# A change to a kernel

A Trainium2 kernel in raw Bass. Each change is traced through the code before it is run; then its result is given, and at the end why.

## The inputs

From the reference program:

~~~python
kernel_name = 'mk_adaln_d1_jaxref_r4_ee35c0'
~~~

The reference program's inputs, by name, type and shape:

~~~text
L0_attn_x: float32 [2, 2048, 256]
L0_attn_Wq: float32 [256, 1024]
L0_attn_Wk: float32 [256, 1024]
L0_attn_Wv: float32 [256, 1024]
L0_attn_Wo: float32 [1024, 256]
L0_ffn_g1: float32 [256]
L0_ffn_g2: float32 [256]
L0_ffn_Wq: float32 [256, 256]
L0_ffn_Wkc: float32 [64, 256]
L0_ffn_Wvc: float32 [64, 256]
L0_ffn_Wo: float32 [256, 256]
L0_ffn_Wr: float32 [8, 256]
L0_ffn_expert_bias: float32 [8]
L0_ffn_sW1: float32 [256, 256]
L0_ffn_sW2: float32 [256, 256]
L0_ffn_sW3: float32 [256, 256]
L0_ffn_eW1: float32 [8, 256, 256]
L0_ffn_eW2: float32 [8, 256, 256]
L0_ffn_eW3: float32 [8, 256, 256]
L0_c: float32 [2, 256]
L0_wmod: float32 [256, 1536]
~~~

## The kernel

This version passes the check below. Parts that the changes do not touch are left out, as marked.

~~~python
from contextlib import ExitStack
import concourse.bass as bass
from concourse import mybir
ALU = mybir.AluOpType
ACT = mybir.ActivationFunctionType
AX = mybir.AxisListType
F32 = mybir.dt.float32
F32R = mybir.dt.float32r
BF16 = mybir.dt.bfloat16
P = 128
D = 256
KD = D // P
NB = 2
SEQ = 2048
TOK = NB * SEQ
CH = 512
CT = CH // P
NC = SEQ // CH
NG = NB * NC
NT = SEQ // P
EPS_LN = 1e-5
EPS_RMS = 1e-6
H1 = 16
DH = 64
WIN = 64
HP = H1 // 2
KW = WIN + P
SW = 2 * P
NEG = -3.0e38
H2 = 4
KT = SEQ // P
NE = 8
FF = 256
KF = FF // P
NBLK = 40
START = 1
def begin_counts(nc, sems):
    for s in sems:
        nc.tensor.sem_inc(s, START)
    nc.all_engine_barrier()
class PhaseSemaphores:
    def __init__(self, nc):
        self.nc, self.taken = nc, []
    def __enter__(self):
        return self
    def take(self, name):
        self.taken.append(self.nc.alloc_semaphore(name))
        return self.taken[-1]
    def __exit__(self, *failure):
        if failure[0] is None:
            self.nc.all_engine_barrier()
            self.nc.clear_and_free_semaphores(self.taken)
            self.nc.all_engine_barrier()
def modulation_rows(nc, sems, block_name, ctx, A, rows, row, plus_one, on_vector):
    sb = lambda n, s, d: ctx.enter_context(nc.sbuf_tensor(block_name + n, s, d))
    c_raw = sb("c_raw", [P, KD, NB], F32)
    c_silu = sb("c_silu", [P, KD, NB], F32)
    c_wide = sb("c_wide", [P, KD, NB, P], F32)
    wmod = sb("wmod", [P, KD, len(rows), D], F32)
    ps = [ctx.enter_context(nc.psum_tensor(f"{block_name}mod_ps{i}", [P, 512], F32)) for i in range(2)]
    s_in, s_silu, s_wide, s_mm, s_out, s_late = (
        sems.take(block_name + n) for n in ("mod_in", "mod_silu", "mod_wide", "mod_mm", "mod_out", "mod_late"))
    first = NB * on_vector
    def load(sp):
        sp.dma_start(c_raw[:], A["cT"]).then_inc(s_in, 16)
        for j, row in enumerate(rows):
            sp.dma_start(wmod[:, :, j, :], A["wmod"][:, :, row, :]).then_inc(s_in, 16)
    def scalar(act):
        act.wait_ge(s_in, 16 * (1 + len(rows)))
        nc.scalar.activation(c_silu[:], c_raw[:], ACT.Silu).then_inc(s_silu, 1)
    def scalar_rows(act):
        for n in range(first, NB * len(rows)):
            j, b = n // NB, n % NB
            act.wait_ge(s_mm, n + 1)
            nc.scalar.activation(row(j, b), ps[n % 2][:, 0:D], ACT.Copy, bias=1.0 if plus_one[j] else 0.0).then_inc(s_late, 1)
    def tensor(pe):
        pe.wait_ge(s_wide, 1)
        n = 0
        for j in range(len(rows)):
            for b in range(NB):
                if 2 <= n < first + 2:
                    pe.wait_ge(s_out, n - 1)
                elif n >= 2:
                    pe.wait_ge(s_late, n - 1 - first)
                for k in range(KD):
                    mm = nc.tensor.matmul(ps[n % 2][:, 0:D], c_wide[:, k, b, :], wmod[:, k, j, :],
                                          start=(k == 0), stop=(k == KD - 1))
                mm.then_inc(s_mm, 1)
                n += 1
    def vector(dve):
        dve.wait_ge(s_silu, 1)
        nc.vector.tensor_copy(c_wide[:].rearrange("p k b m -> p (k b) m"),
                              c_silu[:].rearrange("p k (b o) -> p (k b) o", o=1).to_broadcast([P, KD * NB, P])
                              ).then_inc(s_wide, 1)
        n = 0
        for j in range(on_vector):
            for b in range(NB):
                dve.wait_ge(s_mm, n + 1)
                add = 1.0 if plus_one[j] else 0.0
                nc.vector.tensor_scalar(row(j, b), ps[n % 2][:, 0:D], add, None, ALU.add).then_inc(s_out, 1)
                n += 1
    return load, scalar, scalar_rows, tensor, vector, (s_out, first), (s_late, NB * len(rows) - first)
def floor_gate(nc, dve, gate, size, s_g, on=None):
    v = on or nc.vector
    v.tensor_scalar(size, gate, -1.0, 0.25, ALU.mult, ALU.max).then_inc(s_g, 1)
    dve.wait_ge(s_g, 1)
    v.tensor_tensor(size, size, gate, ALU.max).then_inc(s_g, 1)
    dve.wait_ge(s_g, 2)
    v.tensor_scalar(gate, gate, 0.0, 2.0, ALU.is_ge, ALU.mult).then_inc(s_g, 1)
    dve.wait_ge(s_g, 3)
    v.tensor_scalar(gate, gate, -1.0, None, ALU.add).then_inc(s_g, 1)
    dve.wait_ge(s_g, 4)
    v.tensor_tensor(gate, gate, size, ALU.mult).then_inc(s_g, 1)
def newton_rsqrt(nc, dve, root, var, scratch, wait, done):
    nc.vector.tensor_tensor(scratch, root, root, ALU.mult).then_inc(done, 1)
    wait(1)
    nc.vector.scalar_tensor_tensor(out=scratch, in0=var, scalar=-0.5, in1=scratch, op0=ALU.mult, op1=ALU.mult).then_inc(done, 1)
    wait(2)
# ... lines 119 to 731 left out
        for drams, raw, hi, lo in sources:
            nc.scalar.copy(hi, raw).then_inc(s_hi, 1)
    def vector(dve):
        for i, (drams, raw, hi, lo) in enumerate(sources):
            dve.wait_ge(s_hi, i + 1)
            nc.vector.tensor_tensor(lo, raw, hi.bitcast(F32), ALU.subtract).then_inc(s_lo, 1)
    return load, scalar, vector
def make_ident(nc, pool, ident, s_id):
    nc.gpsimd.memset(ident[:], 0.0).then_inc(s_id, 1)
    pool.wait_ge(s_id, 1)
    nc.gpsimd.affine_select(out=ident[:], in_=ident[:], compare_op=ALU.not_equal, fill=1.0, base=0,
                            pattern=[[-1, P]], channel_multiplier=1).then_inc(s_id, 1)
def latent_attention(nc, sems, A, x1, x2, sum_squares, mv):
    with ExitStack() as ctx:
        sb = lambda n, s, d: ctx.enter_context(nc.sbuf_tensor("la_" + n, s, d))
        wq = [sb(f"wq{s}", [P, KD, H2, P], F32R) for s in ("hi", "lo")]
        wk = [sb(f"wk{s}", [P, KD, P], F32R) for s in ("hi", "lo")]
        wv = [sb(f"wv{s}", [P, KD, D], F32R) for s in ("hi", "lo")]
        wo = [sb(f"wo{s}", [P, H2, D], F32R) for s in ("hi", "lo")]
        ident = sb("ident", [P, P], F32)
        bc = sb("bc", [P, 2, NB, D], F32)
        g1 = sb("g1", [P, D], F32)
        stats = sb("stats", [P, CT, 6], F32)
        rstd, var, newton = (sb(n, [P, TOK // P], F32) for n in ("rstd", "var", "newton"))
        ms, rrms, newton2 = (sb(n, [P, CT], F32) for n in ("ms", "rrms", "newton2"))
        square = sb("square", [P, D], F32)
        xa = sb("xa", [P, CT, D], F32)
        nxT = [sb(f"nxT{s}", [P, KD, CH], F32R) for s in ("hi", "lo")]
        q_st = sb("q_st", [P, H2, SEQ], F32R)
        kk = [sb(f"k{s}", [P, SEQ], F32R) for s in ("hi", "lo")]
        v_st = sb("v_st", [P, KT, P], F32R)
        q_now = sb("q_now", [P, H2, P], F32R)
        prob = sb("prob", [P, H2, SEQ], F32)
        HALF = SEQ // 2
        nmax = sb("nmax", [P, H2, 2], F32)
        nall = sb("nall", [P, H2], F32)
        rsum = sb("rsum", [P, H2, 2], F32)
        level = sb("level", [P, H2, 2], F32)
        part = sb("part", [P, H2, 2], F32)
        rtot = sb("rtot", [P, H2], F32)
        rinv = sb("rinv", [P, H2], F32)
        pT = [sb(f"pT{s}", [P, KT, 2, P], F32R) for s in ("hi", "lo")]
        oT = [sb(f"oT{s}", [P, H2, P], F32R) for s in ("hi", "lo")]
        b_s = ctx.enter_context(nc.psum_tensor("la_b_s", [P, 4, 512], F32))
        b_t = [ctx.enter_context(nc.psum_tensor(f"la_b_t{i}", [P, 512], F32)) for i in range(2)]
        b_o = ctx.enter_context(nc.psum_tensor("la_b_o", [P, 512], F32))
        b_y = ctx.enter_context(nc.psum_tensor("la_b_y", [P, 512], F32))
        PREP = dict(nx=CT, nT=KD, nhi=KD, nlo=KD, qp=H2, qhi=H2, qlo=H2, kp=1, khi=1, klo=1, vp=2, vhi=2, vlo=2)
        TILE = dict(qn=H2, s=2 * H2, mxp=2 * H2, nm=H2, exp=2 * H2, lev=H2, pt=H2, rt=H2, rc=H2, pn=2 * H2, t=4 * H2, thi=4 * H2,
                    tlo=4 * H2, pv=8, ohi=2, olo=2, y=1, res=1, sqr=1)
        S = {n: sems.take("la_" + n) for n in [*PREP, *TILE, "carrier"]}
        begin_counts(nc, [S[n] for n in (*PREP, *TILE)])
        block = ctx.enter_context(nc.Block())
        nothing = lambda *a: None
        zeros = sb("zeros", [P, D], F32)
        s_zero, s_clear = sems.take("la_zero"), sems.take("la_clear")
        flat = lambda w: [x[:].rearrange("p a b -> p (a b)") for x in w]
        flat4 = lambda w: [x[:].rearrange("p a b c -> p (a b c)") for x in w]
        raw = [prob[:, 0, 0:1024], prob[:, 1, 0:256], prob[:, 1, 512:1024], prob[:, 2, 0:1024]]
        parts = list(zip(raw, (flat4(wq), flat(wk), flat(wv), flat(wo))))
        s_x = [sems.take(f"la_x{g}") for g in range(NG)]
        s_w = [sems.take(f"la_w{i}") for i in range(4)]
        L = {n: sems.take("la1_" + n) for n in
             "rows g1 id wh wl bn ag var sd rs nwt xn h sq ms sd2 rs2 nwt2".split()}
        def of_tile(g, t):
            return x2[:, g * CT + t, :]
        def token_parts(g, s):
            if g % 2 == 0:
                return nxT[s]
            return pT[s][:, 0:KD * CH // (2 * P), :, :].rearrange("p a h n -> p (a h n)").rearrange("p (k n) -> p k n", k=KD)
        @block.sync
        def _(sp):
            sp.dma_start(x2[:, 0:CT, :], x1[:, 0:CT, :]).then_inc(s_x[0], 16)
            sp.dma_start(bc[:], A["rows"][:, 0:2, :, :]).then_inc(L["rows"], 16)
            sp.dma_start(g1[:], A["g1"].to_broadcast([P, D])).then_inc(L["g1"], 16)
            sp.dma_start(raw[0], A["wq2"]).then_inc(s_w[0], 16)
            sp.dma_start(raw[1], A["wk2"]).then_inc(s_w[1], 16)
            sp.dma_start(raw[2], A["wv2"]).then_inc(s_w[2], 16)
            for half in range(2):
                sp.dma_start(raw[3][DH * half:DH * half + DH, :], A["wo2"]).then_inc(s_w[3], 16)
            for g in range(1, NG):
                sp.dma_start(x2[:, g * CT:(g + 1) * CT, :], x1[:, g * CT:(g + 1) * CT, :]).then_inc(s_x[g], 16)
            sp.wait_ge(s_zero, 1)
            EACH = 8
            for rows in A["x_sorted"]:
                for j in range(0, NBLK, EACH):
                    sp.dma_start(rows.rearrange("(j p) d -> p j d", p=P)[:, j:j + EACH, :],
                                 zeros[:].rearrange("p (o d) -> p o d", o=1).to_broadcast([P, EACH, D])).then_inc(s_clear, 16)
            sp.wait_ge(s_clear, 16 * (NB * NBLK // EACH))
        def phases(eng, prep, tile, drain):
            for b in range(NB):
                def tiles_need(name, n, apart=False):
                    if name in PREP:
                        eng.wait_ge(S[name], START + b * (NC * PREP[name]) + (NC * PREP[name] if n is None else max(n, 0)))
                    else:
                        eng.wait_ge(S[name], START + b * (NT * TILE[name]) + max(n, 0))
                    if apart or eng is nc.sync:
                        eng.sem_inc(S["carrier"], 1)
                for c in range(NC):
                    def need(name, n, apart=False):
                        g = b * NC + c
                        if name in PREP:
                            eng.wait_ge(S[name], START + g * PREP[name] + max(n, 0))
                        else:
                            eng.wait_ge(S[name], START + b * (NT * TILE[name]))
                        if apart or eng is nc.sync:
                            eng.sem_inc(S["carrier"], 1)
                    prep(need, b, c)
                tile(lambda name, n, apart=False: tiles_need(name, n, apart), b, 0, True)
                with eng.Fori(1, NT) as n:
                    def later(name, k, apart=False):
                        if name in PREP:
                            eng.wait_ge(S[name], START + (b + 1) * (NC * PREP[name]))
                        else:
                            eng.wait_ge(S[name], START + (b * NT + n) * TILE[name] + k)
                        if apart or eng is nc.sync:
                            eng.sem_inc(S["carrier"], 1)
                    tile(later, b, n, False)
                drain(lambda name, k, apart=False: tiles_need(name, NT * TILE[name] + k, apart), b)
        @block.gpsimd
        def _(pool):
            make_ident(nc, pool, ident, L["id"])
            nc.gpsimd.memset(zeros[:], 0.0).then_inc(s_zero, 1)
            def tile(need, b, n, first):
                for h in range(H2):
                    if first:
                        need("qlo", None, apart=True)
                    need("s", 2 * (h - H2) + 2, apart=True)
                    nc.gpsimd.tensor_copy(q_now[:, h, :], q_st[:, h, bass.ds(n * P, P)]).then_inc(S["qn"], 1)
                    if h == 0 and not first:
                        normalise(need, -1, H2 - 1)
                for m in range(H2 - 1):
                    normalise(need, m, m)
            def normalise(need, m, h):
                need("lev", m + 1, apart=True)
                nc.gpsimd.tensor_tensor(part[:, h, :], rsum[:, h, :], level[:, h, :], ALU.mult).then_inc(S["pt"], 1)
                need("pt", m + 1, apart=True)
                nc.gpsimd.tensor_tensor(rtot[:, h:h + 1], part[:, h, 0:1], part[:, h, 1:2], ALU.add).then_inc(S["rt"], 1)
                need("rc", m + 1, apart=True)
                for j in range(2):
                    p = prob[:, h, HALF * j:HALF * j + HALF]
                    nc.gpsimd.tensor_scalar(p, p, rinv[:, h:h + 1], level[:, h, j:j + 1], ALU.mult, ALU.mult).then_inc(S["pn"], 1)
            phases(pool, nothing, tile, lambda need, b: normalise(need, -1, H2 - 1))
        @block.scalar
        def _(act):
            def root(part, tiles):
                act.wait_ge(L["var"], part + 1)
                nc.scalar.activation(rstd[:, tiles], var[:, tiles], ACT.Sqrt).then_inc(L["sd"], 1)
            def squares(g):
                for t in range(CT):
                    act.wait_ge(L["h"], g * CT + t + 1)
                    if g * CT + t:
                        act.wait_ge(L["sq"], g * CT + t)
                    nc.scalar.activation(square[:], of_tile(g, t), ACT.Square, accum_out=ms[:, t:t + 1]).then_inc(L["sq"], 1)
            def root_mean(g):
                act.wait_ge(L["ms"], g + 1)
                nc.scalar.activation(rrms[:], ms[:], ACT.Sqrt).then_inc(L["sd2"], 1)
            def begin():
                root(0, slice(0, TOK // P - CT))
                for i, (src, (hi, lo)) in enumerate(parts):
                    if i == 3:
                        squares(0)
                        root_mean(0)
                        tokens_hi(0)
                    act.wait_ge(s_w[i], 16 if i < 3 else 32)
                    nc.scalar.copy(hi, src).then_inc(L["wh"], 1)
                squares(1)
# ... lines 899 to 943 left out
            def tile(need, b, n, first):
# ... lines 945 to 967 left out
                if not first:
                    residual_squares(need, b * NT + n - 1)
# ... lines 970 to 974 left out
            def drain(need, b):
# ... lines 976 to 981 left out
                residual_squares(need, b * NT + NT - 1)
# ... lines 983 to 985 left out
        def _(dve):
# ... lines 987 to 1094 left out
            def add_y(need, b, n):
                need("y", 0)
                at = x2[:, bass.ds(b * NT + n, 1), :].rearrange("p o d -> p (o d)")
# ... lines 1098 to 1129 left out
            def drain(need, b):
# ... lines 1131 to 1137 left out
                add_y(need, b, NT - 1)
# ... lines 1139 to 1244 left out
                    if before:
                        transposes(need, m - 1, h + 1, 0, False)
                    scores(need, m + 1, m + 1, 1, False)
                    if before:
                        transposes(need, m - 1, h + 1, 1, False)
                    if m == 2 and not first:
                        out_proj(need)
                    if before:
                        transposes(need, m - 1, h + 1, 2, False)
                        pv(need, (m - 2) // 2, 0)
                        transposes(need, m - 1, h + 1, 3, False)
                        pv(need, (m - 2) // 2, 1)
            def drain(need, b):
                for m in range(3):
                    if m % 2 == 0:
                        pv(need, (m - 4) // 2, 2)
                        pv(need, (m - 4) // 2, 3)
                    if m < 2:
                        for j in range(4):
                            transposes(need, m - 2, m - 2 + H2, j, False)
                    if m == 1:
                        pv(need, -1, 0)
                        pv(need, -1, 1)
                out_proj(need)
            phases(pe, prep, tile, drain)
def experts(nc, sems, A, x1, x2, ms, out):
    TT = TOK // P
    with ExitStack() as ctx:
        sb = lambda n, s, d: ctx.enter_context(nc.sbuf_tensor("ex_" + n, s, d))
        wx = [sb(f"wx{s}", [P, NE + 1, 3 * KD, FF], F32R) for s in ("hi", "lo")]
        xa = sb("xa", [P, TT, D], F32)
        bc = sb("bc", [P, 1, NB, D], F32)
        ident = sb("ident", [P, P], F32)
        g2 = sb("g2", [P, D], F32)
        bias = sb("bias", [P, NE], F32)
        rank = sb("rank", [P, NE], F32)
        wr = [sb(f"wr{s}", [P, KD, NE], F32R) for s in ("hi", "lo")]
        rrms = sb("rrms", [P, TT], F32)
        before = sb("before", [P, P], BF16)
        ones = sb("ones", [P, P], BF16)
        upto = sb("upto", [P, NE, NE], BF16)
        filled = sb("filled", [P, NT], BF16)
        number = sb("number", [P, NBLK], BF16)
        arena = sb("arena", [P, 12, D], F32)
        staged = lambda i: arena[:, 6 * (i % 2):6 * (i % 2) + 6, :]
        s_w = [sems.take(f"ex_w{e}") for e in range(2)]
        lg = sb("lg", [P, TT, NE], F32)
        lg2 = sb("lg2", [P, TT, NE], F32)
        pick = [sb(f"pick{i}", [P, TT, NE], F32) for i in range(2)]
        taken = sb("taken", [P, TT, NE], BF16)
        top = [sb(f"top{i}", [P, TT], F32) for i in range(5)]
        raw, newton = lg[:, 0:KD, :].rearrange("p k e -> p (k e)"), top[0]
        each = lg[:].rearrange("p (h t) e -> p h e t", h=NB)
        blocks = sb("blocks", [P, NB, NE], F32)
        ends = sb("ends", [P, NB, NE], F32)
        first = sb("first", [P, NB, NE], F32)
        row = sb("row", [P, 2, TT], mybir.dt.uint32)
        owner = sb("owner", [P, NBLK, NE], BF16)
        table_f = sb("table_f", [P, NB, NBLK], F32)
        table = sb("table", [P, NB, NBLK], mybir.dt.int32)
        XR, YR, GR, OR = 4, 3, 8, 5
        xs, ys, res = arena[:, 0:XR, :], arena[:, XR:XR + YR, :], arena[:, XR + YR:XR + YR + OR, :]
        xT = [sb(f"xT{s}", [P, 2, KD, P], F32R) for s in ("hi", "lo")]
        sil = sb("sil", [P, 2, FF], F32)
        hid = sb("hid", [P, 2, FF], F32)
        hT = [sb(f"hT{s}", [P, 2, KF, P], F32R) for s in ("hi", "lo")]
        back = xa[:, 0:2 * GR, :].rearrange("p (r k) d -> p r k d", k=2)
        bank = lambda n: ctx.enter_context(nc.psum_tensor("ex_" + n, [P, 512], F32))
        b_x, b_gu, b_h = ([bank(f"{n}{i}") for i in range(2)] for n in ("b_x", "b_gu", "b_h"))
        b_y, b_d = bank("b_y"), bank("b_d")
        x_sorted, y_sorted = A["x_sorted"], A["y_sorted"]
        rows_of = lambda dram, j: dram[j // NBLK][j % NBLK * P:j % NBLK * P + P, :]
        S = {n: sems.take("ex_" + n) for n in
             ("nx xT xhi xlo lgm gu sil hm t2 hhi hlo y ya yd whi wlo step exp cum place table back0 back1 back2 back3 done").split()}
        s_xs = [sems.take(f"ex_xs{i}") for i in range(XR)]
        s_ys = [sems.take(f"ex_ys{i}") for i in range(YR)]
        s_back = [sems.take(f"ex_g{i}") for i in range(GR)]
        s_res = [sems.take(f"ex_res{i}") for i in range(OR)]
        s_out = [sems.take(f"ex_out{i}") for i in range(OR)]
        AHEAD = 2
        s_put = [sems.take(f"ex_put{i}") for i in range(AHEAD)]
        L = {n: sems.take("ex1_" + n) for n in "id con wr wrh wrl bias g2 row ms root rs nwt".split()}
        block = ctx.enter_context(nc.Block())
        SHARED0, SPARSE0, SPARSE1, SHARED1 = 0, NT, NT + NBLK, NT + 2 * NBLK
        ITEMS = 2 * NT + 2 * NBLK
        def tile_of(n):
            return n if n < SPARSE0 else (n - SHARED1 + NT if n >= SHARED1 else None)
        def block_of(n):
            return n - SPARSE0 if tile_of(n) is None else None
        def shared_before(n):
            return min(n, NT) + max(n - SHARED1, 0)
        def at_least(eng, name, n):
            if n > 0:
                eng.wait_ge(S[name], n)
        def y_taken(eng, n):
            if n < 0:
                return
            if tile_of(n) is None:
                eng.wait_ge(S["ya"], block_of(n) + 1)
            else:
                eng.wait_ge(S["yd"], shared_before(n + 1))
        COMBINE = {SPARSE1 + 5 + 2 * t: t for t in range(NT)}
        COMBINE.update({SHARED1 + 4 + t: NT + t for t in range(NT)})
        LAST = ITEMS + 5
        @block.sync
        def _(sp):
            def load(j):
                if j % NBLK == 0:
                    for i in range(AHEAD):
                        sp.wait_ge(s_put[i], 16 * (j // NBLK + 1) * 2 * NT // AHEAD)
                at_least(sp, "xT", TT + SPARSE0 + j - XR + 1 if j >= XR else 0)
                sp.dma_start(xs[:, j % XR, :], rows_of(x_sorted, j)).then_inc(s_xs[j % XR], 16)
            def store(j):
                sp.wait_ge(S["ya"], j + 1)
                sp.dma_start(rows_of(y_sorted, j), ys[:, j % YR, :]).then_inc(s_ys[j % YR], 16)
            def load_residual(t):
                if t >= OR:
                    sp.wait_ge(s_out[t % OR], 16 * (t // OR))
                sp.dma_start(res[:, t % OR, :], x1[:, t, :]).then_inc(s_res[t % OR], 16)
            def store_out(t):
                sp.wait_ge(S["done"], 4 * t + 4)
                sp.dma_start(out[:, t, :], res[:, t % OR, :]).then_inc(s_out[t % OR], 16)
            sp.dma_start(g2[:], A["g2"].to_broadcast([P, D])).then_inc(L["g2"], 16)
            sp.dma_start(raw, A["wr8"]).then_inc(L["wr"], 16)
            sp.dma_start(staged(0), A["experts"][:, NE, :, :]).then_inc(s_w[0], 16)
            sp.dma_start(staged(1), A["experts"][:, 0, :, :]).then_inc(s_w[1], 16)
            sp.dma_start(bias[:], A["bias"].to_broadcast([P, NE])).then_inc(L["bias"], 16)
            sp.dma_start(bc[:], A["rows"][:, 2:3, :, :]).then_inc(L["row"], 16)
            for i in range(2, NE + 1):
                sp.wait_ge(S["wlo"], i - 1)
                sp.dma_start(staged(i), A["experts"][:, i - 1, :, :]).then_inc(s_w[i % 2], 16)
            sp.wait_ge(S["wlo"], NE + 1)
            for j in range(2 * NBLK):
                load(j)
                if j >= 7:
                    store(j - 7)
                if j >= NBLK + 1 and (j - NBLK - 1) % 2 == 0 and (j - NBLK - 1) // 2 < NT:
                    t = (j - NBLK - 1) // 2
                    if t >= 5:
                        store_out(t - 5)
                    load_residual(t) if t < OR else None
                    if t >= 5:
                        load_residual(t - 5 + OR)
            for j in range(2 * NBLK - 7, 2 * NBLK):
                store(j)
            for t in range(NT - 5, TT):
                store_out(t)
                if t + OR < TT:
                    load_residual(t + OR)
            for i in range(OR):
                sp.wait_ge(s_out[i], 16 * ((TT - 1 - i) // OR + 1))
        @block.scalar
        def _(act):
            def split(i):
                act.wait_ge(s_w[i % 2], 16 * (i // 2 + 1))
                nc.scalar.copy(wx[0][:, (i - 1) % (NE + 1), :, :], staged(i)).then_inc(S["whi"], 1)
            def x_hi(xi):
                at_least(act, "xT", xi + 1)
                if 2 <= xi < TT + 2:
                    at_least(act, "lgm", xi - 1)
                at_least(act, "gu", xi - 1 - TT)
                nc.scalar.copy(xT[0][:, xi % 2, :, :].rearrange("p k n -> p (k n)"), b_x[xi % 2][:, 0:D]).then_inc(S["xhi"], 1)
            def silu(n):
                at_least(act, "gu", n + 1)
                at_least(act, "hm", n - 1)
                nc.scalar.activation(sil[:, n % 2, :], b_gu[n % 2][:, 0:FF], ACT.Silu).then_inc(S["sil"], 1)
            def h_hi(n):
                at_least(act, "t2", n + 1)
                at_least(act, "y", n - 1)
                nc.scalar.copy(hT[0][:, n % 2, :, :].rearrange("p k n -> p (k n)"), b_h[n % 2][:, 0:FF]).then_inc(S["hhi"], 1)
            def y_out(n):
                j = block_of(n)
                at_least(act, "y", n + 1)
                if j >= YR:
                    act.wait_ge(s_ys[j % YR], 16 * (j // YR))
                nc.scalar.copy(ys[:, j % YR, :], b_y[:, 0:D]).then_inc(S["ya"], 1)
            def exponentials(j):
                act.wait_ge(S["step"], (3, 19)[j])
                a = (lg2[:].rearrange("p t e -> p (t e)"), top[2][:])[j]
                nc.scalar.activation(a, a, ACT.Exp).then_inc(S["exp"], 1)
            act.wait_ge(L["ms"], 1)
            nc.scalar.activation(rrms[:], ms[:], ACT.Sqrt).then_inc(L["root"], 1)
            act.wait_ge(L["wr"], 16)
            nc.scalar.copy(wr[0][:].rearrange("p k n -> p (k n)"), raw).then_inc(L["wrh"], 1)
            split(0)
            for t in range(TT):
                x_hi(t)
                if t % 4 == 3:
                    split(t // 4 + 1)
            x_hi(TT)
            exponentials(0)
            for n in range(ITEMS + 3):
                if n >= 3 and block_of(n - 3) is not None:
                    y_out(n - 3)
                if n + 1 < ITEMS:
                    x_hi(TT + n + 1)
                if n < ITEMS:
                    silu(n)
                if n == 6:
                    exponentials(1)
                if 1 <= n <= ITEMS:
                    h_hi(n - 1)
        @block.gpsimd
        def _(pool):
            make_ident(nc, pool, ident, L["id"])
            for e in range(NE):
                nc.gpsimd.memset(rank[:, e:e + 1], float(NE - e)).then_inc(L["con"], 1)
            for k in range(NT):
                nc.gpsimd.memset(filled[:, k:k + 1], float(P * k)).then_inc(L["con"], 1)
            for j in range(NBLK):
                nc.gpsimd.memset(number[:, j:j + 1], float(j)).then_inc(L["con"], 1)
            CONST = NE + NT + NBLK
            nc.gpsimd.memset(ones[:], 1.0).then_inc(L["con"], 1)
            nc.gpsimd.memset(before[:], 1.0).then_inc(L["con"], 1)
            nc.gpsimd.memset(upto[:], 1.0).then_inc(L["con"], 1)
            pool.wait_ge(L["con"], CONST + 3)
            nc.gpsimd.affine_select(out=before[:], in_=before[:], compare_op=ALU.is_ge, fill=0.0, base=-1,
                                    pattern=[[1, P]], channel_multiplier=-1).then_inc(L["con"], 1)
            nc.gpsimd.affine_select(out=upto[:], in_=upto[:], compare_op=ALU.is_ge, fill=0.0, base=0,
                                    pattern=[[1, NE], [-1, NE]], channel_multiplier=0).then_inc(L["con"], 1)
            for e in range(NE):
                pool.wait_ge(S["whi"], e + 2)
                nc.gpsimd.tensor_tensor(wx[1][:, e, :, :], staged(e + 1), wx[0][:, e, :, :].bitcast(F32),
                                        ALU.subtract).then_inc(S["wlo"], 1)
            def scatter(h):
                for t in range(h * NT, h * NT + NT):
                    for k in range(2):
                        i = 2 * t + k
                        if i >= AHEAD:
                            pool.wait_ge(s_put[i % AHEAD], 16 * (i // AHEAD))
                        nc.gpsimd.indirect_dma_start(x_sorted[h], bass.IndirectOffsetOnAxis(row[:, k, t:t + 1], 0),
                                                     xa[:, t, :], None).then_inc(s_put[i % AHEAD], 16)
            def gather(h):
                for i in range(YR):
                    last = (h + 1) * NBLK - 1
                    pool.wait_ge(s_ys[i], 16 * ((last - i) // YR + 1))
                for t in range(h * NT, h * NT + NT):
                    if t >= GR:
                        pool.wait_ge(S["done"], 4 * (t - GR) + 4)
                    for k in range(2):
                        nc.gpsimd.indirect_dma_start(back[:, t % GR, k, :], None, y_sorted[h],
                                                     bass.IndirectOffsetOnAxis(row[:, k, t:t + 1], 0)).then_inc(s_back[t % GR], 16)
            pool.wait_ge(S["place"], 2)
            scatter(0)
            scatter(1)
            for i in range(AHEAD):
                pool.wait_ge(s_put[i], 16 * 2 * TT // AHEAD)
            pool.wait_ge(S["xT"], TT + NT)
            gather(0)
            gather(1)
        @block.vector
        def _(dve):
            v = nc.vector
            def nx(t):
                v.scalar_tensor_tensor(out=xa[:, t, :], in0=x2[:, t, :], scalar=rrms[:, t:t + 1], in1=g2[:],
                                       op0=ALU.mult, op1=ALU.mult).then_inc(S["nx"], 1)
            def x_lo(xi):
                at_least(dve, "xhi", xi + 1)
                v.tensor_tensor(xT[1][:, xi % 2, :, :].rearrange("p k n -> p (k n)"), b_x[xi % 2][:, 0:D],
                                xT[0][:, xi % 2, :, :].rearrange("p k n -> p (k n)").bitcast(F32), ALU.subtract).then_inc(S["xlo"], 1)
            def hidden(n):
                at_least(dve, "sil", n + 1)
                at_least(dve, "t2", n - 1)
                v.tensor_tensor(hid[:, n % 2, :], b_gu[n % 2][:, FF:2 * FF], sil[:, n % 2, :], ALU.mult).then_inc(S["hm"], 1)
            def h_lo(n):
                at_least(dve, "hhi", n + 1)
                v.tensor_tensor(hT[1][:, n % 2, :, :].rearrange("p k n -> p (k n)"), b_h[n % 2][:, 0:FF],
                                hT[0][:, n % 2, :, :].rearrange("p k n -> p (k n)").bitcast(F32), ALU.subtract).then_inc(S["hlo"], 1)
            def add_shared(n):
                t = tile_of(n)
                at_least(dve, "y", n + 1)
                at_least(dve, "nx", t + 1)
                v.tensor_tensor(x2[:, t, :], b_y[:, 0:D], x2[:, t, :], ALU.add).then_inc(S["yd"], 1)
            at = [0]
            def step(x):
                at[0] += 1
                x.then_inc(S["step"], 1)
                dve.wait_ge(S["step"], at[0])
            wide = lambda a: a.rearrange("p (t o) -> p t o", o=1).to_broadcast([P, TT, NE])
            ranks = rank[:].rearrange("p (o e) -> p o e", o=1).to_broadcast([P, TT, NE])
            def logits():
                dve.wait_ge(L["con"], NE + NT + NBLK + 5)
                dve.wait_ge(L["bias"], 16)
                dve.wait_ge(S["lgm"], TT)
                step(v.tensor_tensor(lg[:], b_d[:, 0:TT * NE].rearrange("p (t e) -> p t e", e=NE),
                                     bias[:].rearrange("p (o e) -> p o e", o=1).to_broadcast([P, TT, NE]), ALU.add))
                step(v.tensor_reduce(top[0][:], lg[:], AX.X, ALU.max))
                step(v.tensor_tensor(lg2[:], lg[:], wide(top[0][:]), ALU.subtract))
            def probabilities():
                dve.wait_ge(S["exp"], 1)
                step(v.tensor_reduce(top[0][:], lg2[:], AX.X, ALU.add))
                step(v.reciprocal(top[0][:], top[0][:]))
                step(v.tensor_tensor(lg[:], lg2[:], wide(top[0][:]), ALU.mult))
            def best(i):
                step(v.tensor_reduce(top[i][:], lg[:], AX.X, ALU.max))
                step(v.tensor_tensor(pick[i][:], lg[:], wide(top[i][:]), ALU.is_equal))
                step(v.tensor_tensor(pick[i][:], pick[i][:], ranks, ALU.mult))
                step(v.tensor_reduce(top[4][:], pick[i][:], AX.X, ALU.max))
                step(v.tensor_tensor(pick[i][:], pick[i][:], wide(top[4][:]), ALU.is_equal))
            def without_best():
                step(v.scalar_tensor_tensor(out=lg[:], in0=pick[0][:], scalar=-4.0, in1=lg[:], op0=ALU.mult, op1=ALU.add))
            def both():
                step(v.tensor_tensor(taken[:], pick[0][:], pick[1][:], ALU.add))
                assert at[0] == 18, at
                step(v.tensor_tensor(top[2][:], top[1][:], top[0][:], ALU.subtract))
            def regions():
                dve.wait_ge(S["cum"], 1)
                total = b_d[:, 0:NB * NE].rearrange("p (h e o) -> p h e o", h=NB, o=1)
                for h in range(NB):
                    step(v.tensor_tensor(each[:, h, :, :], total[:, h, :, :].to_broadcast([P, NE, NT]),
                                         filled[:].rearrange("p (o k) -> p o k", o=1).to_broadcast([P, NE, NT]), ALU.is_gt))
                step(v.tensor_reduce(blocks[:], each, AX.X, ALU.add))
                for h in range(NB):
# ... lines 1558 to 1562 left out
            def places():
                place = lg2[:].rearrange("p (h t) e -> p h t e", h=NB)
                inside = b_d[:, 256:512].rearrange("p (h t e) -> p h t e", h=NB, e=NE)
                for h in range(NB):
                    step(v.tensor_tensor(place[:, h, :, :], inside[:, h, :, :], first[:, h:h + 1, :].to_broadcast([P, NT, NE]), ALU.add))
# ... lines 1568 to 1571 left out
            def owners():
                for h in range(NB):
                    step(v.tensor_tensor(owner[:], number[:].rearrange("p (j o) -> p j o", o=1).to_broadcast([P, NBLK, NE]),
                                         ends[:, h:h + 1, :].to_broadcast([P, NBLK, NE]), ALU.is_ge))
# ... lines 1576 to 1582 left out
            def combine(t):
                h, r = t // NT, t % GR
# ... lines 1585 to 1616 left out
            for n in range(LAST + NT):
# ... lines 1618 to 1643 left out
        def _(pe):
# ... lines 1645 to 1667 left out
            def counts():
# ... lines 1669 to 1673 left out
                for h in range(NB):
                    for t in range(NT - 1):
                        nc.tensor.matmul(cum[:, h, t + 1:, :], ones[:], O[:, h, t:t + 1, :].to_broadcast([P, NT - 1 - t, NE]),
                                         start=False, stop=(t == NT - 2), skip_group_check=True)
                for h in range(NB):
                    for t in range(NT):
                        x = nc.tensor.matmul(b_d[:, NE * h:NE * h + NE], ones[:], O[:, h, t, :], start=False, stop=(t == NT - 1),
# ... lines 1681 to 1685 left out
            def find(j):
                if j == 0:
                    pe.wait_ge(S["table"], 1)
                which[j] = pe.value_load(table[0:1, j // NBLK, j % NBLK:j % NBLK + 1], min_val=0, max_val=NE - 1)
# ... lines 1690 to 1694 left out
            def gate_up(n):
                at_least(pe, "xlo", TT + n + 1)
                at_least(pe, "hm", n - 1)
                if n in (0, SPARSE0):
# ... lines 1699 to 1763 left out
def program(nc, x, arrays, out):
    A = arrays
    x1 = nc.dram_tensor("x1_scratch", [P, TOK // P, D], F32).ap()
    A["x_sorted"], A["y_sorted"] = ([nc.dram_tensor(f"{n}{h}", [NBLK * P, D], F32).ap() for h in range(NB)]
# ... lines 1768 to 1794 left out
~~~

## The check

Each version is built for the chip and then run in the instruction-level simulator with its race detector on. The run must end, and the outputs must be finite and agree with the reference within bounds. A version can fail by a data race, a semaphore race, a deadlock, NaN or inf, wrong values, a read of memory that it has not written, or a refusal by the build. The simulator fills memory that was never written with NaN and refuses most reads of bytes that still belong to an earlier tile. The race detector takes semaphore waits and drains, with what follows from them, as order. Queue order serves between TensorE's matmuls and transposes, except in the row-tile case below; on another engine it does not order a compute instruction's write after an earlier compute instruction's read, whatever the distance. It also counts as data races, when nothing orders them, two engines on one PSUM bank and 32-partition quadrant, reads included; two matmuls from different row tiles of one tiling mode into one bank and quadrant; and two Pool instructions in which different Q7 cores both read or both write the same 16 partitions, the cores being counted from each operand's start partition. A wait on an engine's compute instruction covers its earlier compute instructions. Most reads of SBUF or PSUM bytes last written under another tensor's name are refused, padding included.

## Change 1, to the kernel above

~~~diff
--- before.py
+++ after.py
@@ -1470,8 +1470,6 @@
                 for t in range(h * NT, h * NT + NT):
                     for k in range(2):
                         i = 2 * t + k
-                        if i >= AHEAD:
-                            pool.wait_ge(s_put[i % AHEAD], 16 * (i // AHEAD))
                         nc.gpsimd.indirect_dma_start(x_sorted[h], bass.IndirectOffsetOnAxis(row[:, k, t:t + 1], 0),
                                                      xa[:, t, :], None).then_inc(s_put[i % AHEAD], 16)
             def gather(h):
~~~

### Trace

1. The diff has one hunk, inside `scatter(h)` on the Pool queue. It deletes `if i >= AHEAD:` and `pool.wait_ge(s_put[i % AHEAD], 16 * (i // AHEAD))`. The places touched are the two semaphores `s_put[0]` and `s_put[1]`, the DRAM tensors `x_sorted[0]` and `x_sorted[1]`, the SBUF source `xa`, and the index tensor `row`. No shape, operand or increment changes.

2. Counts. NT = 16, TT = 4096 / 128 = 32, AHEAD = 2. `scatter(0)` runs t = 0..15, so i = 0..31. `scatter(1)` runs t = 16..31, so i = 32..63. Even i increments `s_put[0]` by 16 and odd i increments `s_put[1]` by 16. Each half gives 16 DMAs to each semaphore, or 256, and both halves give 512. Totals are unchanged, so no wait lacks increments. Deadlock for want of a count is closed by `.then_inc(s_put[i % AHEAD], 16)`, which stays.

3. Before the change, i = 2 waited for `s_put[0]` at 16, i = 3 for `s_put[1]` at 16, a middle trip i = 32 for `s_put[0]` at 256, and i = 63 for `s_put[1]` at 16 * 31 = 496. So each semaphore had at most one DMA in flight, and the first DMA of half 1 on each semaphore was issued only after that semaphore held 256. After the change, once `pool.wait_ge(S["place"], 2)` passes, Pool issues all 64 DMAs with no wait printed between them.

4. Waiters on `s_put`. There are two. Pool waits `16 * 2 * TT // AHEAD` = 512 on each before the gathers. The sync queue's `load(j)`, when `j % NBLK == 0`, waits `16 * (j // NBLK + 1) * 2 * NT // AHEAD`: 256 at j = 0 and 512 at j = 40.

5. Does 512 still have one meaning? It is the sum of every increment ever made on that semaphore, so it is met only when all 32 of its DMAs have landed. Pool's final wait and the load at j = 40 close.

6. Does 256 still mean that half 0 has landed? The wait at j = 0 needs 16 full DMAs on `s_put[0]`. Those meant are i = 0, 2, ..., 30, but i = 32, 34, ... add to the same semaphore and may now be in flight. The Trainium skill's page on DMA says that nothing orders DMAs across the 16 engines, that a DMA's 16 increments come from engines finishing independently, and that two DMAs in flight sharing one semaphore let the later one's early completions fill the earlier one's count. So 15 completed DMAs of half 0 plus 16 units from half 1 reach 256 with i = 30 still unlanded. Different increments can meet this wait.

7. Could another wait keep half 1 back until the sync engine has passed 256? Between `scatter(0)` and `scatter(1)` there is nothing in the printed lines. Inside `scatter` nothing is left either. The sync engine's earlier `sp.wait_ge(S["wlo"], NE + 1)` concerns weights, and does not order half 1's increments after the 256 wait. Shared queue order on Pool does not keep half 1's increments behind the 256 wait. The suspicion stands.

8. The consequence for data: after the wait at j = 0, `sp.dma_start(xs[:, j % XR, :], rows_of(x_sorted, j))` reads `x_sorted[0]` rows that an unlanded scatter of half 0 may still write. For j = 0..3 no other wait in `load` applies, so this DRAM read is also unordered. It follows from the faulty count, so it is the second fault.

9. Writes between scatters. Adjacent DMAs such as i = 0 and i = 1 were already in flight together, on rows picked by `row`; removing the wait adds more such pairs. The lines computing `row` are left out, so the overlap of rows is not judged here.

10. `xa` as source. Its first `xa[:, 0:16, :]` is reused as `back` by the gathers. Pool's 512 wait, closed in step 5, precedes `gather(0)`, so no scatter is still reading it. Descriptor room for 64 queued scatters is a hardware concern whose limit in the simulator is not printed; it is left undecided.

11. Forecast. The wait for 256 on each `s_put` is ambiguous whatever the actual finishing order, since nothing orders half 1's increments after it or after the increments it counts. That is a semaphore race, met at the sync engine's first `load`. The data race on `x_sorted[0]` depends on it and ranks next; stale rows giving wrong values rank last. The version should fail with a semaphore race.

Verdict before the run: it fails with a semaphore race (chance of passing: 5 in 100).

### Result

The version failed with a semaphore race.

~~~text
SemaphoreRace: SP (I-10787) waits for semaphore $153 ex_put0 >= 256, which can be met by Pool (I-12693) (incremented it to 16), Pool (I-12699) (incremented it to 32), Pool (I-12705) (incremented it to 48), Pool (I-12711) (incremented it to 64), Pool (I-12717) (incremented it to 80), Pool (I-12723) (incremented it to 96), Pool (I-12729) (incremented it to 112), Pool (I-12735) (incremented it to 128), Pool (I-12741) (incremented it to 144), Pool (I-12747) (incremented it to 160), Pool (I-12753) (incremented it to 176), Pool (I-12759) (incremented it to 192), Pool (I-12765) (incremented it to 208), Pool (I-12771) (incremented it to 224), Pool (I-12777) (incremented it to 240), Pool (I-12783) (incremented it to 256) and also by Pool (I-12735) (incremented it to 128), Pool (I-12741) (incremented it to 144), Pool (I-12747) (incremented it to 160), Pool (I-12753) (incremented it to 176), Pool (
~~~

## Trying a fix

Step 6 found this: the sync engine's wait on `ex_put0 >= 256` is met by the sixteen Pool increments up to I-12783, or by a second set starting at I-12735; the message is cut there. The repair orders `scatter(1)` after both half-0 totals, without per-DMA waits.

~~~diff
--- before.py
+++ after.py
@@ -1485,4 +1485,6 @@
             pool.wait_ge(S["place"], 2)
             scatter(0)
+            for i in range(AHEAD):
+                pool.wait_ge(s_put[i], 16 * 2 * NT // AHEAD)
             scatter(1)
             for i in range(AHEAD):
~~~

Pool reaches 256 on both semaphores only through all of half 0, and half 1's increments then come after those counted, so the sync wait has one meaning. The totals stay 512 and nothing in half 0 needs the sync engine, so no deadlock arises. The remaining risk is 32 scatters in flight per half: rows chosen by left-out lines are likely distinct, but an overlap hidden by the first fault would show as a data race. Chance of passing: 88 in 100.

The patched version passed the check.

The run confirms that the patched waits cure the fault, though the patched version was not run on a chip. The overlap within each half, which the change set out to gain, is kept; the overlap between halves is given up. Waiting for both semaphores before i = 32 is slightly more than that one DMA needs. That `row` picks distinct rows was guessed from left-out lines; the run reports no race there, but does not show those lines.

## Why change 1 failed

The rule that decides is the race detector's: among DMA increments on one semaphore, such as these, one that a wait does not count is safe only when it is ordered after the wait or after the increments counted. The Trainium skill's page on DMA gives the mechanism, completions of two DMAs in flight filling one count. Before the change, Pool's wait for 256 at i = 32 and i = 33 gave that order. By that page `load(0)` could read, on a chip, rows that a scatter of half 0 has not yet written.

The trace in hindsight. Step 6 decided it, with step 7 excluding another ordering. The counts 256, 512 and 496 recount correctly. One example in step 6 is false for a chip: 15 completed DMAs of half 0 plus 16 units of half 1 cannot stand with no unit from i = 30, because on each engine the unit for i = 30 comes before that for i = 32.

On a chip the early total needs engines that run ahead: each engine's increment is strongly ordered, so its unit for i = 32 follows its unit for i = 30. Eight engines at 17 and eight at 15 also total 256, with i = 30 partly unlanded, so the conclusion of step 6 holds.

Step 8's data race on `x_sorted[0]` was not reported, and the patched version passes without one. It also passes with up to 32 scatters in flight, so step 9's added pairs raised no race within a half. Step 10's descriptor room for 64 was not tested by it.

To carry over. When a wait that paces DMAs on a shared semaphore is removed, list every intermediate count that any queue still waits for on it, and check whether later DMAs can now supply part of that count, being ordered neither after that wait nor after the increments it counts.
